# Vision layer: gray edges, layer norm, RWKV attention, top-1 expert feed-forward

A Trainium2 kernel in raw Bass, and a series of changes to it. Each change is traced through the code, then its result is given.

The kernel runs 32 image pairs through six stages (`LOAD` to `FFN`), one stage per step, so that step n works on pair n - stage in each stage, and `at.has(stage)` drops a stage that has no pair. The Tensor engine fills eight PSUM banks that the stages share; the Scalar engine evacuates banks and evaluates the activations, the Vector engine does the statistics, scans and elementwise work, and the sync queue moves planes and results. In the second normalisation, `transpose_normed2` fills banks 4 and 7, the Scalar engine copies them to `normed2_t`, and `route_logits` and `first_layer` read that copy. Semaphores alone order the engines: producers increment them, and consumers wait for counts that, within the steps, `at.count` or `at.dma_count` derives.

## The inputs

The reference program's inputs, by name, type and shape:

~~~text
x: float32 [64, 3, 256, 256]
L0_tok_scharr: float32 [2, 1, 3, 3]
L0_attn_w: float32 [256]
L0_attn_u: float32 [256]
L0_attn_time_mix_k: float32 [1, 1, 256]
L0_attn_time_mix_v: float32 [1, 1, 256]
L0_attn_time_mix_r: float32 [1, 1, 256]
L0_attn_Wk: float32 [256, 256]
L0_attn_Wv: float32 [256, 256]
L0_attn_Wr: float32 [256, 256]
L0_attn_Wo: float32 [256, 256]
L0_ffn_Wg: float32 [8, 256]
L0_ffn_ln_scale: float32 [8, 256]
L0_ffn_ln_bias: float32 [8, 256]
L0_ffn_W1: float32 [8, 256, 64]
L0_ffn_b1: float32 [8, 64]
L0_ffn_W2: float32 [8, 64, 256]
L0_ffn_b2: float32 [8, 256]
~~~

## The kernel

This version passes the check below. Parts that the changes do not touch are left out, as marked.

~~~python
import concourse.bass as bass
from concourse import mybir
from contextlib import ExitStack
F32 = mybir.dt.float32
F32R = mybir.dt.float32r
BF16 = mybir.dt.bfloat16
ALU = mybir.AluOpType
ACT = mybir.ActivationFunctionType
AXIS_X = mybir.AxisListType.X
GRAY_WEIGHTS = (0.2989, 0.587, 0.114)
LN_EPS = 1e-5
NEVER = -1e38
BONUS_CAP = 40.0
MASK_OUT = -float(2 ** 40)
LOAD, GRAY, EDGE, WKV, PROJ, FFN = range(6)
UNROLL = 4
SETUP_PARAMS, SETUP_CONV = 7, 7
SETUP_PROJECTIONS, SETUP_EXPERTS, SETUP_ALL = 11, 20, 23
CLEARED_B2, CLEARED_IDENT, CLEARED_TAPS, CLEARED_MASK = 1, 3, 7, 17
class Step:
    def __init__(self, j, u, pairs):
        self.j, self.u, self.pairs = j, u, pairs
    def first(self):
        return isinstance(self.j, int) and UNROLL * self.j + self.u == 0
    def has(self, stage):
        return not isinstance(self.j, int) or 0 <= UNROLL * self.j + self.u - stage < self.pairs
    def buf(self, stage, n=2):
        return (self.u - stage) % n
    def count(self, stage, per_pair, k, back=0):
        v = self.j * (UNROLL * per_pair) + (per_pair * (self.u - stage - back) + k)
        return min(max(0, v), per_pair * self.pairs) if isinstance(v, int) else v
    def dma_count(self, stage, dmas, n=2, back=0):
        v = self.j * (UNROLL // n * 16 * dmas) + 16 * dmas * ((self.u - stage - back) // n + 1)
        return max(0, v) if isinstance(v, int) else v
def vision_layer(nc, x, scharr, w, u, time_mix_k, time_mix_v, time_mix_r, Wk, Wv, Wr, Wo,
                 Wg, ln_scale, ln_bias, W1, b1, W2, b2, out):
    B, NCOL, T, D = x.shape
    E, _, H = W1.shape
    P = 128
    PAIRS = B // 2
    HALF = T // P
    CH = D // P
    NB = HALF * 2
    NM = E * H // P
    assert T == 256 and D == 256 and NCOL == 3 and E == 8 and E * H == 512
    assert PAIRS % UNROLL == 0 and PAIRS // UNROLL >= 2
    ROW_W, ROW_U, ROW_TM = 0, 2, (4, 6, 8)
    ROW_SCALE, ROW_BIAS, ROW_B1 = 10, 10 + E * CH, 10 + 2 * E * CH
    ROWS = ROW_B1 + NM
    ROW_TILE = 32
    TILES = T // ROW_TILE
    PITCH = D + 2
    IMAGE = (T + 2) * PITCH
    TAPS = 3 * ROW_TILE + 6
    X_DMAS = 10
    x_planes = x.rearrange("n c h w -> (n c) h w")
    gray_dram = nc.dram_tensor("gray_dram", [2, 2, T + 2, PITCH], F32).ap()
    with ExitStack() as ctx:
        def sb(name, shape, dt=F32):
            return ctx.enter_context(nc.sbuf_tensor(name, shape, dt))
        def sem(name):
            return ctx.enter_context(nc.semaphore(name))
# ... lines 63 to 77 left out
        fresh = sb("fresh", [P, NB, T + 1])
        decay = sb("decay", [P, NB, T + 1])
        bonus = sb("bonus", [P, NB, T])
        den = sb("den", [P, NB, T])
        abs_a = sb("abs_a", [P, HALF, 2 * D])
        rwkv = sb("rwkv", [P, NB, T])
        resid = [sb(f"resid{i}", [P, NB, D]) for i in range(4)]
        normed2 = sb("normed2", [P, NB, D])
        normed2_t = sb("normed2_t", [P, CH, 2, T])
        route = sb("route", [P, NB, P], BF16)
        route_t = sb("route_t", [P, 2, T], BF16)
        hidden = sb("hidden", [P, NM, 2, T])
        stats = [sb(f"stats{i}", [P, NB, 6]) for i in range(2)]
        moments = [sb(f"moments{i}", [P, NB, 2]) for i in range(2)]
        log_var = [sb(f"log_var{i}", [P, NB]) for i in range(2)]
        rstd = [sb(f"rstd{i}", [P, NB]) for i in range(2)]
        neg_shift = sb("neg_shift", [P, NB])
        best = sb("best", [P, NB])
        rank = sb("rank", [P, NB, E])
        best_rank = sb("best_rank", [P, NB])
        ident = sb("ident", [P, P])
        ident_bf = sb("ident_bf", [P, P], BF16)
        taps = sb("taps", [P, 3, ROW_TILE])
        conv_w = sb("conv_w", [P, 2, ROW_TILE])
        params = sb("params", [P, ROWS])
        w_t = [sb(f"w_{n}_t", [P, CH, D]) for n in "kvro"]
        wg_t = sb("wg_t", [P, CH, ROW_TILE])
        logits_t = sb("logits_t", [P, P])
        w1_t = sb("w1_t", [P, CH, E * H])
        b1_full = sb("b1_full", [P, NM])
        w2_sb = sb("w2_sb", [P, NM, D])
        b2_parts = sb("b2_parts", [P, D], BF16)
        mask_rows = sb("mask_rows", [P, E * H], BF16)
        exp_w = sb("exp_w", [P, CH])
        neg_exp_w = sb("neg_exp_w", [P, CH])
        cap_less_u = sb("cap_less_u", [P, CH])
        cap = sb("cap", [P, 1])
        eps = sb("eps", [P, 2])
        descending = sb("descending", [P, E])
        scharr_dj = sb("scharr_dj", [P, 6])
        w_raw = [(gate, bonus)[i // 2][:, 2 * (i % 2):2 * (i % 2) + 2, :] for i in range(4)]
        wg_raw = edge[3][0:E, 0, :]
        params_raw = edge[3][0:ROWS, 1, 0:P]
        b2_raw = edge[3][:, 2, :]
        b2_rest = edge[3][:, 3, :]
        b2_mid = den_state[:, 0, 0:128].bitcast(BF16)
        w1_raw = hidden[:, 0:2, :, :].rearrange("p a b c -> p a (b c)")
        bank = [ctx.enter_context(nc.psum_tensor(f"bank{i}", [P, 512], F32)) for i in range(8)]
        BANK_EDGE, BANK_WO, BANK_K, BANK_V, BANK_R = (3, 5, 1, 2), (0, 1), (7, 1), (4, 1), (3, 2)
        BANK_HIDDEN, BANK_NORMED2, BANK_Y, BANK_NORMED = (4, 6, 7, 5), (4, 7), (3, 0), (7, 4)
        BANK_LOGITS_T, BANK_LOGITS, BANK_ROUTE, BANK_W = 6, 4, 5, (4, 6, 7, 0)
        logits = bank[BANK_LOGITS][:, 0:P].rearrange("p (b e) -> p b e", b=NB)[:, :, 0:E]
        route_ps = bank[BANK_ROUTE][:, 0:256].bitcast(BF16)
        params_ps, wg_ps, b1_ps = bank[0][:, 0:ROWS], bank[6][:, 0:CH * E], bank[6][:, 64:64 + NM * E]
        planes_in = [sem(f"planes_in{i}") for i in range(2)]
        s_params_in, s_scharr_dj_in, s_borders = sem("params_in"), sem("scharr_dj_in"), sem("borders")
        s_wo_in = sem("wo_in")
        s_w_in, s_wg_in, s_w1_in, s_w2_in = sem("w_in"), sem("wg_in"), sem("w1_in"), sem("w2_in")
        s_b2_in = sem("b2_in")
        s_cleared, s_built = sem("cleared"), sem("built")
        s_dve_setup, s_act_setup, s_pe_setup = sem("dve_setup"), sem("act_setup"), sem("pe_setup")
        gray_out = [sem(f"gray_out{i}") for i in range(2)]
        s_rows_loaded = sem("rows_loaded")
        stored = [sem(f"stored{i}") for i in range(4)]
        s_red_blue, s_gray = sem("red_blue"), sem("gray_done")
        s_edge_ps, s_abs, s_edge = sem("edge_ps"), sem("abs"), sem("edge_done")
        s_stats, s_moments, s_log_var, s_rstd = [[sem(f"{n}{i}") for i in range(2)] for n in (
            "stats", "moments", "log_var", "rstd")]
        s_shift, s_normed, s_normed_ps, s_normed_t = sem("shift"), sem("normed"), sem("normed_ps"), sem("normed_t")
        s_diff, s_mix_k, s_mix_v, s_mix_r = sem("diff"), sem("mix_k"), sem("mix_v"), sem("mix_r")
        s_k_ps, s_v_ps, s_r_ps, s_v, s_gate = sem("k_ps"), sem("v_ps"), sem("r_ps"), sem("v"), sem("gate")
        s_max, s_gap, s_fresh_arg, s_decay_arg, s_cap_arg, s_fresh, s_bonus = [sem(n) for n in (
            "max_done", "gap_done", "fresh_arg", "decay_arg", "cap_arg", "fresh_done", "bonus_done")]
        s_den_state, s_den, s_fresh_v, s_num_state = [sem(n) for n in (
            "den_state_done", "den_done", "fresh_v_done", "num_state_done")]
        s_log_den, s_recip, s_bonus_v, s_num, s_gated, s_rwkv = [sem(n) for n in (
            "log_den", "recip", "bonus_v", "num", "gated", "rwkv_done")]
        s_wo_ps, s_resid = sem("wo_ps"), sem("resid_done")
        s_normed2, s_normed2_ps, s_normed2_t = sem("normed2_done"), sem("normed2_ps"), sem("normed2_t_done")
        s_logits_ps, s_logits_t, s_logits = sem("logits_ps"), sem("logits_t_done"), sem("logits_done")
        s_best, s_hits, s_ranked, s_best_rank, s_route, s_route_ps, s_route_t = [sem(n) for n in (
            "best_done", "hits", "ranked", "best_rank_done", "route", "route_ps", "route_t")]
        s_hidden_ps, s_masked, s_hidden, s_y_ps, s_result = [sem(n) for n in (
            "hidden_ps", "masked", "hidden_done", "y_ps", "result_done")]
        def wait(eng, semaphore, value):
            if not isinstance(value, int) or value > 0:
                eng.wait_ge(semaphore, value)
        def run_steps(eng, step, setup_before={}):
            for i in range(UNROLL):
# ... lines 167 to 180 left out
        def _(sp):
            def load_planes(j, c, buf):
                for half in range(HALF):
                    first = j * (UNROLL * 6) + 6 * c
                    src = x_planes[bass.ds(first, 6), half * P:(half + 1) * P, :]
                    sp.dma_start(planes[buf][:, 2 * half:2 * half + 2, :, :].rearrange("p i c w -> p (i c) w"),
                                 src.rearrange("n p w -> p n w")).then_inc(planes_in[buf], 16)
# ... lines 188 to 222 left out
            def step(at):
                if at.has(LOAD) and not at.first():
                    wait(sp, s_gray, at.count(LOAD, 1, 1, back=2))
                    load_planes(at.j, at.u, at.buf(LOAD))
                if at.has(GRAY):
                    b = at.buf(GRAY)
                    wait(sp, s_gray, at.count(GRAY, 1, 1))
                    for half in range(HALF):
                        if half == 1:
                            wait(sp, s_edge_ps, at.count(GRAY, 4, 4, back=1))
                        dst = gray_dram[b, :, 1 + half * P:1 + (half + 1) * P, :].rearrange("i p w -> p i w")
                        sp.dma_start(dst, gray[:, 2 * half:2 * half + 2, :]).then_inc(gray_out[b], 16)
# ... lines 235 to 247 left out
                if at.has(FFN):
                    b = at.buf(FFN, 4)
                    for half in range(HALF):
                        wait(sp, s_result, at.count(FFN, 2, half + 1))
                        first = at.j * (UNROLL * 2) + 2 * (at.u - FFN)
                        dst = out[bass.ds(first, 2), half * P:(half + 1) * P, :].rearrange("n p w -> p n w")
                        sp.dma_start(dst, resid[b][:, 2 * half:2 * half + 2, :]).then_inc(stored[b], 16)
            run_steps(sp, step, {2: load_later_weights})
            for i in range(4):
# ... lines 257 to 305 left out
        def _(dve):
            own = [0]
            def done(ins):
                own[0] += 1
                ins.then_inc(s_dve_setup, 1)
                dve.wait_ge(s_dve_setup, own[0])
# ... lines 312 to 327 left out
            dve.wait_ge(s_pe_setup, 1)
            done(dve.tensor_copy(params[:, :], params_ps))
            assert own[0] == SETUP_CONV
            def setup_projections():
                dve.tensor_scalar(cap_less_u[:, :], params[:, ROW_U:ROW_U + CH], -1.0, BONUS_CAP,
                                  ALU.mult, ALU.add)
                dve.wait_ge(s_act_setup, 1)
                done(dve.tensor_scalar(neg_exp_w[:, :], exp_w[:, :], -1.0, None, ALU.mult))
                dve.wait_ge(s_pe_setup, 2)
                for i in range(3):
                    scale_weights(i, 1.0)
                assert own[0] == SETUP_PROJECTIONS
            def setup_first():
                setup_projections()
                setup_experts()
            def scale_weights(i, scale):
                done(dve.tensor_scalar(w_t[i][:, :, :].rearrange("p a d -> p (a d)"), bank[BANK_W[i]][:, :],
                                       scale, None, ALU.mult))
            def setup_output_projection():
                dve.wait_ge(s_pe_setup, 3)
                scale_weights(3, 0.5)
                done(dve.tensor_copy(wg_t[:, :, 0:E], wg_ps.rearrange("p (c e) -> p c e", c=CH)))
                for m in range(NM):
                    for i in range(2):
                        rows = slice(64 * i, 64 * i + 64)
                        col = m * E + 2 * m + i
                        ins = dve.tensor_tensor(b1_full[rows, m:m + 1], b1_ps[rows, col:col + 1],
                                                params[rows, ROW_B1 + m:ROW_B1 + m + 1], ALU.add)
                done(ins)
                assert own[0] == SETUP_ALL
            def setup_experts():
                dve.wait_ge(s_w1_in, 32)
                for ct in range(CH):
                    cols = params[:, ROW_SCALE + ct:ROW_BIAS:CH]
                    done(dve.tensor_tensor(w1_t[:, ct, :].rearrange("p (e h) -> p e h", e=E),
                                           w1_raw[:, ct, :].rearrange("p (e h) -> p e h", e=E),
                                           cols.unsqueeze(2).to_broadcast([P, E, H]), ALU.mult))
                dve.wait_ge(s_b2_in, 48)
                b2_high = b2_parts[:, :]
                done(dve.tensor_copy(b2_mid, b2_raw))
                done(dve.tensor_tensor(b2_rest, b2_raw, b2_mid, ALU.subtract))
                done(dve.tensor_copy(b2_high[0:E, :], b2_mid[0:E, :]))
                done(dve.tensor_copy(b2_mid, b2_rest))
                done(dve.tensor_copy(b2_high[32:32 + E, :], b2_mid[32:32 + E, :]))
                done(dve.tensor_tensor(b2_rest, b2_rest, b2_mid, ALU.subtract))
                done(dve.tensor_copy(b2_high[64:64 + E, :], b2_rest[64:64 + E, :]))
                assert own[0] == SETUP_EXPERTS
            def gray_of(at):
                if not at.has(GRAY):
                    return
                b = at.buf(GRAY)
                wait(dve, planes_in[b], at.dma_count(GRAY, HALF))
                wait(dve, gray_out[1 - b], at.dma_count(GRAY, HALF, back=1))
                dve.scalar_tensor_tensor(out=gray[:, :, 1:D + 1], in0=planes[b][:, :, 0, :],
                                         scalar=GRAY_WEIGHTS[0] / GRAY_WEIGHTS[2], in1=planes[b][:, :, 2, :],
# ... lines 383 to 387 left out
            def edge_sum(half, at):
                if not at.has(EDGE):
                    return
                wait(dve, s_abs, at.count(EDGE, 4, 2 * half + 2))
                hh = edge[at.buf(EDGE, 4)][:, 2 * half:2 * half + 2, :].rearrange("p i w -> p (i w)")
                dve.tensor_tensor(hh, hh, abs_a[:, half, :], ALU.add).then_inc(s_edge, 1)
            def edge_stats(at):
                if not at.has(EDGE):
                    return
                wait(dve, s_edge, at.count(EDGE, 2, 2))
                for b in range(NB):
                    ins = dve.bn_stats(stats[0][:, b, :], edge[at.buf(EDGE, 4)][:, b, :])
                ins.then_inc(s_stats[0], 1)
            def resid_stats(at):
                if not at.has(PROJ):
                    return
                wait(dve, s_resid, at.count(PROJ, 2, 2))
                for b in range(NB):
                    ins = dve.bn_stats(stats[1][:, b, :], resid[at.buf(PROJ, 4)][:, b, :])
                ins.then_inc(s_stats[1], 1)
            def aggregate(i, stage, at):
                if not at.has(stage):
                    return
                for b in range(NB):
                    ins = dve.bn_aggr(moments[i][:, b, :], stats[i][:, b, :])
                ins.then_inc(s_moments[i], 1)
            def edge_shift(at):
                if not at.has(EDGE):
                    return
                wait(dve, s_rstd[0], at.count(EDGE, 1, 1))
                dve.scalar_tensor_tensor(out=neg_shift[:, :], in0=moments[0][:, :, 0], scalar=-1.0,
                                         in1=rstd[0][:, :], op0=ALU.mult, op1=ALU.mult).then_inc(s_shift, 1)
            def step_difference(at):
                if not at.has(EDGE):
                    return
                wait(dve, s_normed_t, at.count(EDGE, 2, 2))
                dve.tensor_tensor(step_diff[:, :, :], normed_t[:, :, 1:T + 1], normed_t[:, :, 0:T],
                                  ALU.subtract).then_inc(s_diff, 1)
            def mix(i, stage, mix_done, at):
                if not at.has(stage):
# ... lines 428 to 446 left out
            def gap_of(ct, at):
                if not at.has(WKV):
                    return
                wait(dve, s_max, at.count(WKV, 2, 1 + ct))
                dve.tensor_tensor(gap[:, 2 * ct:2 * ct + 2, :], pair_view(bank[BANK_K[ct]]),
                                  max_state[:, 2 * ct:2 * ct + 2, 0:T], ALU.subtract).then_inc(s_gap, 1)
            def den_scan(at):
                if not at.has(WKV):
                    return
                wait(dve, s_fresh, at.count(WKV, 1, 1))
                dve.tensor_tensor_scan(flat(den_state), flat(decay), flat(fresh), 0.0,
                                       ALU.mult, ALU.add).then_inc(s_den_state, 1)
            def fresh_values(at):
                if not at.has(WKV):
                    return
                wait(dve, s_v, at.count(WKV, 2, 2))
                wait(dve, s_den_state, at.count(WKV, 1, 1))
                dve.tensor_tensor(fresh[:, :, 1:T + 1], fresh[:, :, 1:T + 1], v_sb[:, :, :],
                                  ALU.mult).then_inc(s_fresh_v, 1)
            def denominator(at):
                if not at.has(WKV):
                    return
                wait(dve, s_bonus, at.count(WKV, 1, 1))
                dve.tensor_tensor(den[:, :, :], bonus[:, :, :], den_state[:, :, 0:T], ALU.add).then_inc(s_den, 1)
            def num_scan(at):
                if not at.has(WKV):
                    return
                wait(dve, s_fresh_v, at.count(WKV, 1, 1))
                dve.tensor_tensor_scan(flat(num_state), flat(decay), flat(fresh), 0.0,
                                       ALU.mult, ALU.add).then_inc(s_num_state, 1)
            def bonus_values(at):
                if not at.has(WKV):
                    return
                wait(dve, s_den, at.count(WKV, 1, 1))
                dve.tensor_tensor(bonus[:, :, :], bonus[:, :, :], v_sb[:, :, :], ALU.mult).then_inc(s_bonus_v, 1)
            def numerator(at):
                if not at.has(WKV):
                    return
                wait(dve, s_bonus_v, at.count(WKV, 1, 1))
                dve.tensor_tensor(bonus[:, :, :], bonus[:, :, :], num_state[:, :, 0:T], ALU.add).then_inc(s_num, 1)
            def gate_numerator(at):
                if not at.has(WKV):
                    return
                wait(dve, s_gate, at.count(WKV, 2, 2))
                wait(dve, s_num, at.count(WKV, 1, 1))
                dve.scalar_tensor_tensor(out=bonus[:, :, :], in0=gate[:, :, :], scalar=1.0, in1=bonus[:, :, :],
                                         op0=ALU.add, op1=ALU.mult).then_inc(s_gated, 1)
            def gated_wkv(at):
                if not at.has(PROJ):
                    return
                wait(dve, s_gated, at.count(PROJ, 1, 1))
                wait(dve, s_recip, at.count(PROJ, 1, 1))
                dve.tensor_tensor(rwkv[:, :, :], bonus[:, :, :], den[:, :, :], ALU.mult).then_inc(s_rwkv, 1)
            def residual(half, at):
# ... lines 501 to 503 left out
                if half == 0:
                    wait(dve, stored[b], at.dma_count(PROJ, HALF, n=4, back=4))
                wait(dve, s_wo_ps, at.count(PROJ, 2, half + 1))
                dve.tensor_tensor(resid[b][:, 2 * half:2 * half + 2, :], pair_view(bank[BANK_WO[half]]),
                                  edge[b][:, 2 * half:2 * half + 2, :], ALU.add).then_inc(s_resid, 1)
            def normalise2(at):
                if not at.has(PROJ):
                    return
                wait(dve, s_rstd[1], at.count(PROJ, 1, 1))
                for b in range(NB):
                    ins = dve.tensor_scalar(normed2[:, b, :], resid[at.buf(PROJ, 4)][:, b, :],
                                            moments[1][:, b, 0:1], rstd[1][:, b:b + 1], ALU.subtract, ALU.mult)
                ins.then_inc(s_normed2, 1)
            def best_logit(at):
                if not at.has(PROJ):
                    return
                wait(dve, s_logits, at.count(PROJ, 1, 1))
                dve.tensor_reduce(best[:, :], logits, AXIS_X, ALU.max).then_inc(s_best, 1)
            def best_hits(at):
                if not at.has(FFN):
                    return
                wait(dve, s_best, at.count(FFN, 1, 1))
                dve.tensor_tensor(rank[:, :, :], logits, best[:, :].unsqueeze(2).to_broadcast([P, NB, E]),
                                  ALU.is_equal).then_inc(s_hits, 1)
            def rank_hits(at):
                if not at.has(FFN):
                    return
                wait(dve, s_hits, at.count(FFN, 1, 1))
                dve.tensor_tensor(rank[:, :, :], rank[:, :, :], descending[:, :].unsqueeze(1).to_broadcast([P, NB, E]),
                                  ALU.mult).then_inc(s_ranked, 1)
            def first_hit(at):
                if not at.has(FFN):
                    return
                wait(dve, s_ranked, at.count(FFN, 1, 1))
                dve.tensor_reduce(best_rank[:, :], rank[:, :, :], AXIS_X, ALU.max).then_inc(s_best_rank, 1)
            def route_of(at):
                if not at.has(FFN):
                    return
                wait(dve, s_best_rank, at.count(FFN, 1, 1))
                groups = route[:, :, :].rearrange("p b (g e) -> p b g e", g=4)
                dve.tensor_tensor(groups[:, :, :, 0:E], rank[:, :, :].unsqueeze(2).to_broadcast([P, NB, 4, E]),
                                  best_rank[:, :].unsqueeze(2).unsqueeze(3).to_broadcast([P, NB, 4, E]),
                                  ALU.is_equal).then_inc(s_route, 1)
            def result(half, at):
                if not at.has(FFN):
                    return
                total = resid[at.buf(FFN, 4)][:, 2 * half:2 * half + 2, :]
                wait(dve, s_y_ps, at.count(FFN, 2, half + 1))
                dve.tensor_tensor(total, pair_view(bank[BANK_Y[half]]), total, ALU.add).then_inc(s_result, 1)
            def step(at):
                mix(1, WKV, s_mix_v, at)
# ... lines 555 to 572 left out
                edge_stats(at)
                if at.has(EDGE):
                    wait(dve, s_stats[0], at.count(EDGE, 1, 1))
                mix(2, WKV, s_mix_r, at)
                aggregate(0, EDGE, at)
                den_scan(at)
                normalise2(at)
                fresh_values(at)
                edge_shift(at)
                denominator(at)
                num_scan(at)
                bonus_values(at)
                result(0, at)
                numerator(at)
                step_difference(at)
                gate_numerator(at)
                mix(0, EDGE, s_mix_k, at)
                result(1, at)
                best_logit(at)
            def flat(t):
                return t[:, :, :].rearrange("p s t -> p (s t)")
            def pair_view(ps):
                return ps[:, :].rearrange("p (i w) -> p i w", i=2)
            run_steps(dve, step, {2: setup_first, 3: setup_output_projection})
        @block.scalar
        def _(act):
            act.wait_ge(s_dve_setup, SETUP_PARAMS)
            act.activation(exp_w[:, :], params[:, ROW_W:ROW_W + CH], ACT.Exp).then_inc(s_act_setup, 1)
            def log_denominator(at):
                if not at.has(PROJ):
                    return
                wait(act, s_den, at.count(PROJ, 1, 1))
                act.activation(den[:, :, :], den[:, :, :], ACT.Ln).then_inc(s_log_den, 1)
            def reciprocal(at):
                if not at.has(PROJ):
                    return
                wait(act, s_log_den, at.count(PROJ, 1, 1))
                act.activation(den[:, :, :], den[:, :, :], ACT.Exp, scale=-1.0).then_inc(s_recip, 1)
            def absolute(n, at):
                if not at.has(EDGE):
                    return
                half, c = divmod(n, 2)
                total = edge[at.buf(EDGE, 4)][:, 2 * half:2 * half + 2, :].rearrange("p i w -> p (i w)")
                wait(act, s_edge_ps, at.count(EDGE, 4, n + 1))
                act.activation((abs_a[:, half, :], total)[c], bank[BANK_EDGE[n]][:, :], ACT.Abs).then_inc(s_abs, 1)
            def copy_v(ct, at):
                if not at.has(WKV):
                    return
                wait(act, s_v_ps, at.count(WKV, 2, 1 + ct))
                act.activation(v_sb[:, 2 * ct:2 * ct + 2, :], pair_view(bank[BANK_V[ct]]), ACT.Copy).then_inc(s_v, 1)
            def fresh_arg(at):
                if not at.has(WKV):
                    return
                for ct in range(CH):
                    seg = slice(2 * ct, 2 * ct + 2)
                    ins = act.activation(fresh[:, seg, 1:T + 1], gap[:, seg, :], ACT.Relu,
                                         bias=neg_exp_w[:, ct:ct + 1], scale=-1.0)
                ins.then_inc(s_fresh_arg, 1)
            def decay_arg(at):
                if not at.has(WKV):
                    return
                for ct in range(CH):
                    seg = slice(2 * ct, 2 * ct + 2)
                    wait(act, s_gap, at.count(WKV, 2, 1 + ct))
                    ins = act.activation(decay[:, seg, 1:T + 1], gap[:, seg, :], ACT.Relu, bias=exp_w[:, ct:ct + 1])
                ins.then_inc(s_decay_arg, 1)
            def decay_of(at):
                if not at.has(WKV):
                    return
                wait(act, s_decay_arg, at.count(WKV, 1, 1))
                act.activation(decay[:, :, 1:T + 1], decay[:, :, 1:T + 1], ACT.Exp, scale=-1.0)
            def fresh_of(at):
                if not at.has(WKV):
                    return
                wait(act, s_fresh_arg, at.count(WKV, 1, 1))
                act.activation(fresh[:, :, 1:T + 1], fresh[:, :, 1:T + 1], ACT.Exp, scale=-1.0).then_inc(s_fresh, 1)
            def bonus_arg(at):
                if not at.has(WKV):
                    return
                for ct in range(CH):
                    seg = slice(2 * ct, 2 * ct + 2)
                    ins = act.activation(bonus[:, seg, :], gap[:, seg, :], ACT.Relu,
                                         bias=cap_less_u[:, ct:ct + 1], scale=-1.0)
                ins.then_inc(s_cap_arg, 1)
            def bonus_of(at):
                if not at.has(WKV):
                    return
                wait(act, s_cap_arg, at.count(WKV, 1, 1))
                act.activation(bonus[:, :, :], bonus[:, :, :], ACT.Exp, bias=cap[:, :], scale=-1.0).then_inc(s_bonus, 1)
# ... lines 662 to 669 left out
            def copy_route(at):
                if not at.has(FFN):
                    return
                wait(act, s_route_ps, at.count(FFN, 1, 1))
                act.activation(route_t[:, :, :].rearrange("p i t -> p (i t)"), route_ps, ACT.Copy).then_inc(s_route_t, 1)
            def gelu(m, at):
                if not at.has(FFN):
                    return
                if m == 0:
                    wait(act, s_masked, at.count(FFN, 1, 1))
                wait(act, s_hidden_ps, at.count(FFN, 4, m + 1))
                act.activation(hidden[:, m, :, :], pair_view(bank[BANK_HIDDEN[m]]), ACT.Gelu,
                               bias=b1_full[:, m:m + 1]).then_inc(s_hidden, 1)
            def gate_of(ct, at):
                if not at.has(WKV):
                    return
                wait(act, s_r_ps, at.count(WKV, 2, 1 + ct))
                act.activation(gate[:, 2 * ct:2 * ct + 2, :], pair_view(bank[BANK_R[ct]]), ACT.Tanh, scale=0.5
                               ).then_inc(s_gate, 1)
            def normalise(at):
                if not at.has(EDGE):
                    return
                wait(act, s_shift, at.count(EDGE, 1, 1))
                for b in range(NB):
                    ins = act.activation(normed[:, b, :], edge[at.buf(EDGE, 4)][:, b, :], ACT.Identity,
                                         bias=neg_shift[:, b:b + 1], scale=rstd[0][:, b:b + 1])
                ins.then_inc(s_normed, 1)
            def copy_normed2(ct, at):
                if not at.has(PROJ):
                    return
                wait(act, s_normed2_ps, at.count(PROJ, 2, ct + 1))
                act.activation(normed2_t[:, ct, :, :], pair_view(bank[BANK_NORMED2[ct]]), ACT.Copy
                               ).then_inc(s_normed2_t, 1)
            def copy_normed(ct, at):
                if not at.has(EDGE):
                    return
                wait(act, s_normed_ps, at.count(EDGE, 2, ct + 1))
                act.activation(normed_t[:, 2 * ct:2 * ct + 2, 1:T + 1], pair_view(bank[BANK_NORMED[ct]]),
                               ACT.Copy).then_inc(s_normed_t, 1)
            def copy_logits(at):
                if not at.has(PROJ):
                    return
                wait(act, s_logits_ps, at.count(PROJ, 1, 1))
                act.activation(logits_t[:, :], bank[BANK_LOGITS_T][:, 0:P], ACT.Copy).then_inc(s_logits_t, 1)
            def step(at):
                if at.u == 0:
# ... lines 716 to 728 left out
                bonus_arg(at)
                reciprocal_std(1, PROJ, at)
                bonus_of(at)
                copy_v(1, at)
                reciprocal_std(0, EDGE, at)
                for m in range(NM):
                    gelu(m, at)
                gate_of(0, at)
                normalise(at)
                copy_normed2(0, at)
                copy_normed2(1, at)
                copy_normed(0, at)
                copy_normed(1, at)
                gate_of(1, at)
                if at.has(WKV):
                    act.preload_act_table_set("natural_log_exp_and_others")
                copy_logits(at)
            def pair_view(ps):
                return ps[:, :].rearrange("p (i w) -> p i w", i=2)
            act.wait_ge(s_dve_setup, SETUP_CONV)
            run_steps(act, step, {3: lambda: act.wait_ge(s_dve_setup, SETUP_PROJECTIONS)})
        @block.tensor
        def _(pe):
            def transposed_weights(i):
                for ct in range(CH):
                    for dt in range(CH):
                        ins = pe.transpose(bank[BANK_W[i]][:, ct * D + dt * P:ct * D + (dt + 1) * P],
                                           w_raw[i][:, dt, ct * P:(ct + 1) * P], ident[:, :])
                return ins
# ... lines 758 to 765 left out
            def before_projections():
                pe.wait_ge(s_dve_setup, SETUP_PROJECTIONS)
                pe.wait_ge(s_wo_in, 16)
                transposed_weights(3)
# ... lines 770 to 778 left out
            def before_experts():
                pe.wait_ge(s_w2_in, 16)
                pe.wait_ge(s_cleared, CLEARED_MASK)
            def convolve(n, at):
# ... lines 783 to 785 left out
                if n == 0:
                    wait(pe, s_rows_loaded, at.count(EDGE, 16 * X_DMAS, 16 * X_DMAS))
                    wait(pe, s_result, at.count(EDGE, 2, 1, back=4))
                for q in range(4):
                    rows = rows_in[0:TAPS, 4 * half + q, :, :].rearrange("p i w -> p (i w)")
# ... lines 791 to 793 left out
            def project(i, ct, ps, ps_done):
                for kt in range(CH):
                    ins = pe.matmul(ps[:, :], w_t[i][:, kt, ct * P:(ct + 1) * P],
                                    mixed[i][:, 2 * kt:2 * kt + 2, :].rearrange("p i t -> p (i t)"),
                                    start=(kt == 0), stop=(kt == CH - 1))
                ins.then_inc(ps_done, 1)
            def project_k(ct, at):
                if not at.has(WKV):
                    return
                if ct == 0:
                    wait(pe, s_mix_k, at.count(WKV, 1, 1))
                else:
                    wait(pe, s_abs, at.count(WKV, 4, 3, back=-1))
                project(0, ct, bank[BANK_K[ct]], s_k_ps)
            def project_v(ct, at):
                if not at.has(WKV):
                    return
                if ct == 0:
                    wait(pe, s_mix_v, at.count(WKV, 1, 1))
                    wait(pe, s_hits, at.count(WKV, 1, 1, back=2))
                else:
                    wait(pe, s_gap, at.count(WKV, 2, 2))
                    wait(pe, s_resid, at.count(WKV, 2, 2, back=1))
                project(1, ct, bank[BANK_V[ct]], s_v_ps)
            def project_r(ct, at):
                if not at.has(WKV):
                    return
                if ct == 0:
                    wait(pe, s_mix_r, at.count(WKV, 1, 1))
                else:
                    wait(pe, s_abs, at.count(WKV, 4, 4, back=-1))
                project(2, ct, bank[BANK_R[ct]], s_r_ps)
            def output_projection(half, at):
                if not at.has(PROJ):
# ... lines 828 to 830 left out
                else:
                    wait(pe, s_gap, at.count(PROJ, 2, 2, back=-1))
                for i in range(2):
                    for kt in range(CH):
                        ins = pe.matmul(bank[BANK_WO[half]][:, i * D:(i + 1) * D],
                                        rwkv[:, 2 * kt + i, half * P:(half + 1) * P], w_t[3][:, kt, :],
                                        start=(kt == 0), stop=(kt == CH - 1))
                ins.then_inc(s_wo_ps, 1)
            def transpose_route(at):
# ... lines 840 to 843 left out
                    for half in range(HALF):
                        col = i * T + half * P
                        ins = pe.transpose(route_ps[:, col:col + P], route[:, 2 * half + i, :], ident_bf[:, :])
                ins.then_inc(s_route_ps, 1)
            def first_layer(m, at):
                if not at.has(FFN):
                    return
                if m == 0:
                    wait(pe, s_v, at.count(FFN, 2, 1, back=-2))
                for kt in range(CH):
                    ins = pe.matmul(bank[BANK_HIDDEN[m]][:, :], w1_t[:, kt, m * P:(m + 1) * P],
                                    normed2_t[:, kt, :, :].rearrange("p i t -> p (i t)"),
                                    start=(kt == 0 and m < NM - 1), stop=(kt == CH - 1 and m == NM - 1))
                ins.then_inc(s_hidden_ps, 1)
            def mask_out(at):
                if not at.has(FFN):
                    return
                wait(pe, s_route_t, at.count(FFN, 1, 1))
                for m in range(NM):
                    rows = slice(32 * m, 32 * (m + 1))
                    ins = pe.matmul(bank[BANK_HIDDEN[m]][:, :], mask_rows[rows, m * P:(m + 1) * P],
                                    route_t[rows, :, :].rearrange("p i t -> p (i t)"),
                                    start=(m == NM - 1), stop=(m < NM - 1))
                ins.then_inc(s_masked, 1)
            def transposed(src, ps, ct):
                for i in range(2):
                    for half in range(HALF):
                        col = i * T + half * P
                        ins = pe.transpose(ps[:, col:col + P], src[:, 2 * half + i, ct * P:(ct + 1) * P], ident[:, :])
                return ins
            def transpose_normed2(ct, at):
                if not at.has(PROJ):
                    return
                if ct == 0:
                    wait(pe, s_hidden, at.count(PROJ, 4, 1, back=1))
                    wait(pe, s_normed2, at.count(PROJ, 1, 1))
                else:
                    wait(pe, s_hidden, at.count(PROJ, 4, 3, back=1))
                transposed(normed2, bank[BANK_NORMED2[ct]], ct).then_inc(s_normed2_ps, 1)
            def transpose_normed(ct, at):
                if not at.has(EDGE):
                    return
                if ct == 0:
                    wait(pe, s_normed2_t, at.count(EDGE, 2, 2, back=2))
                    wait(pe, s_normed, at.count(EDGE, 1, 1))
                transposed(normed, bank[BANK_NORMED[ct]], ct).then_inc(s_normed_ps, 1)
            def route_logits(at):
                if not at.has(PROJ):
                    return
                wait(pe, s_normed2_t, at.count(PROJ, 2, 2))
                for kt in range(CH):
                    for half in range(HALF):
                        for i in range(2):
                            q = 2 * half + i
                            ins = pe.matmul(bank[BANK_LOGITS_T][32 * q:32 * (q + 1), 0:P], wg_t[:, kt, :],
                                            normed2_t[:, kt, i, half * P:(half + 1) * P],
                                            start=(kt == 0), stop=(kt == CH - 1))
                ins.then_inc(s_logits_ps, 1)
            def transpose_logits(at):
                if not at.has(FFN):
                    return
                wait(pe, s_logits_t, at.count(FFN, 1, 1))
                pe.transpose(bank[BANK_LOGITS][:, 0:P], logits_t[:, :], ident[:, :]).then_inc(s_logits, 1)
            def second_layer(half, at):
                if not at.has(FFN):
                    return
                if half == 0:
                    wait(pe, s_gate, at.count(FFN, 2, 1, back=-2))
                    wait(pe, s_hidden, at.count(FFN, 4, 4))
                for i in range(2):
                    ps = bank[BANK_Y[half]][:, i * D:(i + 1) * D]
                    rows = slice(half * P, (half + 1) * P)
                    for m in range(NM):
                        pe.matmul(ps, hidden[:, m, i, rows], w2_sb[:, m, :], start=(m == 0), stop=False)
                    ins = pe.matmul(ps, route_t[:, i, rows], b2_parts[:, :], start=False, stop=True)
                ins.then_inc(s_y_ps, 1)
            def step(at):
# ... lines 921 to 945 left out
                second_layer(1, at)
            run_steps(pe, step, {3: before_projections, 4: lambda: pe.wait_ge(s_dve_setup, SETUP_ALL),
                                 5: before_experts})
_INS = ['x', 'L0_tok_scharr', 'L0_attn_w', 'L0_attn_u', 'L0_attn_time_mix_k', 'L0_attn_time_mix_v',
        'L0_attn_time_mix_r', 'L0_attn_Wk', 'L0_attn_Wv', 'L0_attn_Wr', 'L0_attn_Wo', 'L0_ffn_Wg',
        'L0_ffn_ln_scale', 'L0_ffn_ln_bias', 'L0_ffn_W1', 'L0_ffn_b1', 'L0_ffn_W2', 'L0_ffn_b2']
_OUTS = [((64, 256, 256), 'float32')]
def kernel(**inputs):
# ... lines 954 to 959 left out
    for name in _INS:
        a = _np.ascontiguousarray(inputs[name])
        arrays[f"in_{name}_dram"] = a
        args.append(nc.dram_tensor(f"in_{name}_dram", a.shape, _mybir.dt.from_np(a.dtype), kind="ExternalInput").ap())
    for i, (shape, dtype) in enumerate(_OUTS):
        dt = _mybir.dt.from_np(_np.dtype(dtype))
        args.append(nc.dram_tensor(f"out_{i}_dram", shape, dt, kind="ExternalOutput").ap())
# ... lines 967 to 971 left out
~~~

## The check

Each version is built for the chip and then run in the instruction-level simulator with its race detector on. The run must end, and the outputs must be finite and agree with the reference within bounds. A version can fail by a data race (a PSUM bank conflict among them), a semaphore race, a deadlock, NaN or inf, wrong values, a read of memory that it has not written, or a refusal by the build. The simulator fills memory that was never written with NaN and refuses most reads of bytes that still belong to an earlier tile.

## Change 1, to the kernel above

~~~diff
--- before.py
+++ after.py
@@ -15,7 +15,7 @@
 LOAD, GRAY, EDGE, WKV, PROJ, FFN = range(6)
 UNROLL = 4
 SETUP_PARAMS, SETUP_CONV = 7, 7
-SETUP_PROJECTIONS, SETUP_EXPERTS, SETUP_ALL = 11, 20, 23
+SETUP_PROJECTIONS, SETUP_EXPERTS, SETUP_ALL = 11, 22, 25
 CLEARED_B2, CLEARED_IDENT, CLEARED_TAPS, CLEARED_MASK = 1, 3, 7, 17
 class Step:
     def __init__(self, j, u, pairs):
@@ -84,6 +84,7 @@
         resid = [sb(f"resid{i}", [P, NB, D]) for i in range(4)]
         normed2 = sb("normed2", [P, NB, D])
         normed2_t = sb("normed2_t", [P, CH, 2, T])
+        normed2_hi, normed2_lo = [sb(f"normed2_{n}", [P, CH, 2, T], F32R) for n in ("hi", "lo")]
         route = sb("route", [P, NB, P], BF16)
         route_t = sb("route_t", [P, 2, T], BF16)
         hidden = sb("hidden", [P, NM, 2, T])
@@ -103,7 +104,7 @@
         w_t = [sb(f"w_{n}_t", [P, CH, D]) for n in "kvro"]
         wg_t = sb("wg_t", [P, CH, ROW_TILE])
         logits_t = sb("logits_t", [P, P])
-        w1_t = sb("w1_t", [P, CH, E * H])
+        w1_hi, w1_lo = [sb(f"w1_{n}", [P, CH, E * H], F32R) for n in ("hi", "lo")]
         b1_full = sb("b1_full", [P, NM])
         w2_sb = sb("w2_sb", [P, NM, D])
         b2_parts = sb("b2_parts", [P, D], BF16)
@@ -121,6 +122,7 @@
         b2_raw = edge[3][:, 2, :]
         b2_rest = edge[3][:, 3, :]
         b2_mid = den_state[:, 0, 0:128].bitcast(BF16)
+        w1_scaled = resid[0][:, :, :].rearrange("p (a b) d -> p a (b d)", a=CH)
         w1_raw = hidden[:, 0:2, :, :].rearrange("p a b c -> p a (b c)")
         bank = [ctx.enter_context(nc.psum_tensor(f"bank{i}", [P, 512], F32)) for i in range(8)]
         BANK_EDGE, BANK_WO, BANK_K, BANK_V, BANK_R = (3, 5, 1, 2), (0, 1), (7, 1), (4, 1), (3, 2)
@@ -154,6 +156,7 @@
             "log_den", "recip", "bonus_v", "num", "gated", "rwkv_done")]
         s_wo_ps, s_resid = sem("wo_ps"), sem("resid_done")
         s_normed2, s_normed2_ps, s_normed2_t = sem("normed2_done"), sem("normed2_ps"), sem("normed2_t_done")
+        s_normed2_hi, s_normed2_lo = sem("normed2_hi_done"), sem("normed2_lo_done")
         s_logits_ps, s_logits_t, s_logits = sem("logits_ps"), sem("logits_t_done"), sem("logits_done")
         s_best, s_hits, s_ranked, s_best_rank, s_route, s_route_ps, s_route_t = [sem(n) for n in (
             "best_done", "hits", "ranked", "best_rank_done", "route", "route_ps", "route_t")]
@@ -359,9 +362,11 @@
                 dve.wait_ge(s_w1_in, 32)
                 for ct in range(CH):
                     cols = params[:, ROW_SCALE + ct:ROW_BIAS:CH]
-                    done(dve.tensor_tensor(w1_t[:, ct, :].rearrange("p (e h) -> p e h", e=E),
+                    done(dve.tensor_tensor(w1_scaled[:, ct, :].rearrange("p (e h) -> p e h", e=E),
                                            w1_raw[:, ct, :].rearrange("p (e h) -> p e h", e=E),
                                            cols.unsqueeze(2).to_broadcast([P, E, H]), ALU.mult))
+                done(dve.tensor_copy(w1_hi[:, :, :], w1_scaled))
+                done(dve.tensor_tensor(w1_lo[:, :, :], w1_scaled, w1_hi[:, :, :].bitcast(F32), ALU.subtract))
                 dve.wait_ge(s_b2_in, 48)
                 b2_high = b2_parts[:, :]
                 done(dve.tensor_copy(b2_mid, b2_raw))
@@ -514,6 +519,12 @@
                     ins = dve.tensor_scalar(normed2[:, b, :], resid[at.buf(PROJ, 4)][:, b, :],
                                             moments[1][:, b, 0:1], rstd[1][:, b:b + 1], ALU.subtract, ALU.mult)
                 ins.then_inc(s_normed2, 1)
+            def normed2_low(ct, at):
+                if not at.has(PROJ):
+                    return
+                wait(dve, s_normed2_hi, at.count(PROJ, 2, ct + 1))
+                dve.tensor_tensor(normed2_lo[:, ct, :, :], pair_view(bank[BANK_NORMED2[ct]]),
+                                  normed2_hi[:, ct, :, :].bitcast(F32), ALU.subtract).then_inc(s_normed2_lo, 1)
             def best_logit(at):
                 if not at.has(PROJ):
                     return
@@ -581,6 +592,8 @@
                 edge_shift(at)
                 denominator(at)
                 num_scan(at)
+                normed2_low(0, at)
+                normed2_low(1, at)
                 bonus_values(at)
                 result(0, at)
                 numerator(at)
@@ -697,9 +710,14 @@
             def copy_normed2(ct, at):
                 if not at.has(PROJ):
                     return
-                wait(act, s_normed2_ps, at.count(PROJ, 2, ct + 1))
                 act.activation(normed2_t[:, ct, :, :], pair_view(bank[BANK_NORMED2[ct]]), ACT.Copy
                                ).then_inc(s_normed2_t, 1)
+            def copy_normed2_high(ct, at):
+                if not at.has(PROJ):
+                    return
+                wait(act, s_normed2_ps, at.count(PROJ, 2, ct + 1))
+                act.activation(normed2_hi[:, ct, :, :], pair_view(bank[BANK_NORMED2[ct]]), ACT.Copy
+                               ).then_inc(s_normed2_hi, 1)
             def copy_normed(ct, at):
                 if not at.has(EDGE):
                     return
@@ -735,7 +753,9 @@
                     gelu(m, at)
                 gate_of(0, at)
                 normalise(at)
+                copy_normed2_high(0, at)
                 copy_normed2(0, at)
+                copy_normed2_high(1, at)
                 copy_normed2(1, at)
                 copy_normed(0, at)
                 copy_normed(1, at)
@@ -850,10 +870,13 @@
                     return
                 if m == 0:
                     wait(pe, s_v, at.count(FFN, 2, 1, back=-2))
+                    wait(pe, s_normed2_lo, at.count(FFN, 2, 2))
                 for kt in range(CH):
-                    ins = pe.matmul(bank[BANK_HIDDEN[m]][:, :], w1_t[:, kt, m * P:(m + 1) * P],
-                                    normed2_t[:, kt, :, :].rearrange("p i t -> p (i t)"),
-                                    start=(kt == 0 and m < NM - 1), stop=(kt == CH - 1 and m == NM - 1))
+                    for n, (weights, part) in enumerate(((w1_hi, normed2_hi), (w1_lo, normed2_hi), (w1_hi, normed2_lo))):
+                        ins = pe.matmul(bank[BANK_HIDDEN[m]][:, :], weights[:, kt, m * P:(m + 1) * P],
+                                        part[:, kt, :, :].rearrange("p i t -> p (i t)"),
+                                        start=(kt == 0 and n == 0 and m < NM - 1),
+                                        stop=(kt == CH - 1 and n == 2 and m == NM - 1))
                 ins.then_inc(s_hidden_ps, 1)
             def mask_out(at):
                 if not at.has(FFN):
@@ -885,6 +908,7 @@
                     return
                 if ct == 0:
                     wait(pe, s_normed2_t, at.count(EDGE, 2, 2, back=2))
+                    wait(pe, s_normed2_lo, at.count(EDGE, 2, 2, back=2))
                     wait(pe, s_normed, at.count(EDGE, 1, 1))
                 transposed(normed, bank[BANK_NORMED[ct]], ct).then_inc(s_normed_ps, 1)
             def route_logits(at):
~~~

The change splits the first-layer operands into F32R high and low parts, accumulates three products per `kt`, and has `normed2_low` subtract on the Vector engine after `s_normed2_hi`. Two things are to be checked: whether `copy_normed2` and `normed2_low` are kept from accessing one PSUM bank at the same time, and whether `normed2_low` has read `bank[4]` before `transpose_logits` rewrites it in every step.

The Scalar engine issues `copy_normed2_high(0, at)` and then `copy_normed2(0, at)`. `BANK_NORMED2` is (4, 7), so both read all of `bank[4]`. The first brings `s_normed2_hi` to 1 for pair 0, and `normed2_low(0, at)` waits for that 1 before it reads `bank[4]`. The second has no wait of its own and increments `s_normed2_t`, on which `normed2_low` does not wait. So the second Scalar read and the Vector read of one bank are free to overlap. The Trainium skill's page "PSUM — Partial Sum Buffer" counts read against read in one bank and quadrant as a collision that returns wrong data.

`transpose_logits` waits on `s_logits_t`, which derives through `route_logits` from `s_normed2_t` and not from `s_normed2_lo`. `transpose_normed` waits on `s_normed2_lo`, but only behind `if not at.has(EDGE):`, so pairs 30 and 31 of 32 lack that wait. This second fault belongs to the last steps; the two reads of `bank[4]` already meet in pair 0.

Verdict: it fails with a data race.

Result: the version failed with a data race.

~~~text
PsumBankConflict: PSUM bank conflict (core 0): DVE READ(bank4) and the earlier Activation READ(bank4) both use PSUM bank 4, partitions 0-31, and nothing orders them: the earlier instruction is Activation instruction #66 and engine DVE is only synchronized with Activation instructions through #65. Two engines may not access one 2048-byte PSUM bank within the same 32-partition quadrant at the same time, reads included and whether or not their bytes overlap (here partitions 0-127 on Activation and 0-127 on DVE): the bank is one single-ported RAM per partition and the hardware does not arbitrate. On trn2 the NEFF runs to completion and NRT reports TRAINIUM_NC_ERROR_TYPE_PSUM_COLLISION (NRT_EXEC_COMPLETED_WITH_ERR, code 1004), a colliding read can return corrupted data and a colliding Activation or DVE write is mostly dropped; measured for every pairing of a PE write, an Activation read or write and a DVE read or write in one block, clean across quadrants and across banks. Order the two with a semaphore wait, or put them on different banks. (neuron-cc's scheduler fences such pairs, in a pass concourse does not run; Tile serializes the accesses to each PSUM bank.)
[cut]
~~~

## Change 2, to the kernel above

This one passes the check and is taken as given; a later change starts from it.

~~~diff
--- before.py
+++ after.py
@@ -154,6 +154,7 @@
             "log_den", "recip", "bonus_v", "num", "gated", "rwkv_done")]
         s_wo_ps, s_resid = sem("wo_ps"), sem("resid_done")
         s_normed2, s_normed2_ps, s_normed2_t = sem("normed2_done"), sem("normed2_ps"), sem("normed2_t_done")
+        s_normed2_hi, s_normed2_lo = sem("normed2_hi_done"), sem("normed2_lo_done")
         s_logits_ps, s_logits_t, s_logits = sem("logits_ps"), sem("logits_t_done"), sem("logits_done")
         s_best, s_hits, s_ranked, s_best_rank, s_route, s_route_ps, s_route_t = [sem(n) for n in (
             "best_done", "hits", "ranked", "best_rank_done", "route", "route_ps", "route_t")]
~~~

## Change 3, on top of change 2

~~~diff
--- before.py
+++ after.py
@@ -15,7 +15,7 @@
 LOAD, GRAY, EDGE, WKV, PROJ, FFN = range(6)
 UNROLL = 4
 SETUP_PARAMS, SETUP_CONV = 7, 7
-SETUP_PROJECTIONS, SETUP_EXPERTS, SETUP_ALL = 11, 20, 23
+SETUP_PROJECTIONS, SETUP_EXPERTS, SETUP_ALL = 11, 22, 25
 CLEARED_B2, CLEARED_IDENT, CLEARED_TAPS, CLEARED_MASK = 1, 3, 7, 17
 class Step:
     def __init__(self, j, u, pairs):
@@ -84,6 +84,7 @@
         resid = [sb(f"resid{i}", [P, NB, D]) for i in range(4)]
         normed2 = sb("normed2", [P, NB, D])
         normed2_t = sb("normed2_t", [P, CH, 2, T])
+        normed2_hi, normed2_lo = [sb(f"normed2_{n}", [P, CH, 2, T], F32R) for n in ("hi", "lo")]
         route = sb("route", [P, NB, P], BF16)
         route_t = sb("route_t", [P, 2, T], BF16)
         hidden = sb("hidden", [P, NM, 2, T])
@@ -103,7 +104,7 @@
         w_t = [sb(f"w_{n}_t", [P, CH, D]) for n in "kvro"]
         wg_t = sb("wg_t", [P, CH, ROW_TILE])
         logits_t = sb("logits_t", [P, P])
-        w1_t = sb("w1_t", [P, CH, E * H])
+        w1_hi, w1_lo = [sb(f"w1_{n}", [P, CH, E * H], F32R) for n in ("hi", "lo")]
         b1_full = sb("b1_full", [P, NM])
         w2_sb = sb("w2_sb", [P, NM, D])
         b2_parts = sb("b2_parts", [P, D], BF16)
@@ -121,6 +122,7 @@
         b2_raw = edge[3][:, 2, :]
         b2_rest = edge[3][:, 3, :]
         b2_mid = den_state[:, 0, 0:128].bitcast(BF16)
+        w1_scaled = resid[0][:, :, :].rearrange("p (a b) d -> p a (b d)", a=CH)
         w1_raw = hidden[:, 0:2, :, :].rearrange("p a b c -> p a (b c)")
         bank = [ctx.enter_context(nc.psum_tensor(f"bank{i}", [P, 512], F32)) for i in range(8)]
         BANK_EDGE, BANK_WO, BANK_K, BANK_V, BANK_R = (3, 5, 1, 2), (0, 1), (7, 1), (4, 1), (3, 2)
@@ -360,9 +362,11 @@
                 dve.wait_ge(s_w1_in, 32)
                 for ct in range(CH):
                     cols = params[:, ROW_SCALE + ct:ROW_BIAS:CH]
-                    done(dve.tensor_tensor(w1_t[:, ct, :].rearrange("p (e h) -> p e h", e=E),
+                    done(dve.tensor_tensor(w1_scaled[:, ct, :].rearrange("p (e h) -> p e h", e=E),
                                            w1_raw[:, ct, :].rearrange("p (e h) -> p e h", e=E),
                                            cols.unsqueeze(2).to_broadcast([P, E, H]), ALU.mult))
+                done(dve.tensor_copy(w1_hi[:, :, :], w1_scaled))
+                done(dve.tensor_tensor(w1_lo[:, :, :], w1_scaled, w1_hi[:, :, :].bitcast(F32), ALU.subtract))
                 dve.wait_ge(s_b2_in, 48)
                 b2_high = b2_parts[:, :]
                 done(dve.tensor_copy(b2_mid, b2_raw))
@@ -515,6 +519,12 @@
                     ins = dve.tensor_scalar(normed2[:, b, :], resid[at.buf(PROJ, 4)][:, b, :],
                                             moments[1][:, b, 0:1], rstd[1][:, b:b + 1], ALU.subtract, ALU.mult)
                 ins.then_inc(s_normed2, 1)
+            def normed2_low(ct, at):
+                if not at.has(PROJ):
+                    return
+                wait(dve, s_normed2_t, at.count(PROJ, 2, ct + 1))
+                dve.tensor_tensor(normed2_lo[:, ct, :, :], pair_view(bank[BANK_NORMED2[ct]]),
+                                  normed2_hi[:, ct, :, :].bitcast(F32), ALU.subtract).then_inc(s_normed2_lo, 1)
             def best_logit(at):
                 if not at.has(PROJ):
                     return
@@ -582,6 +592,8 @@
                 edge_shift(at)
                 denominator(at)
                 num_scan(at)
+                normed2_low(0, at)
+                normed2_low(1, at)
                 bonus_values(at)
                 result(0, at)
                 numerator(at)
@@ -698,9 +710,13 @@
             def copy_normed2(ct, at):
                 if not at.has(PROJ):
                     return
-                wait(act, s_normed2_ps, at.count(PROJ, 2, ct + 1))
                 act.activation(normed2_t[:, ct, :, :], pair_view(bank[BANK_NORMED2[ct]]), ACT.Copy
                                ).then_inc(s_normed2_t, 1)
+            def copy_normed2_high(ct, at):
+                if not at.has(PROJ):
+                    return
+                wait(act, s_normed2_ps, at.count(PROJ, 2, ct + 1))
+                act.activation(normed2_hi[:, ct, :, :], pair_view(bank[BANK_NORMED2[ct]]), ACT.Copy)
             def copy_normed(ct, at):
                 if not at.has(EDGE):
                     return
@@ -736,7 +752,9 @@
                     gelu(m, at)
                 gate_of(0, at)
                 normalise(at)
+                copy_normed2_high(0, at)
                 copy_normed2(0, at)
+                copy_normed2_high(1, at)
                 copy_normed2(1, at)
                 copy_normed(0, at)
                 copy_normed(1, at)
@@ -851,10 +869,13 @@
                     return
                 if m == 0:
                     wait(pe, s_v, at.count(FFN, 2, 1, back=-2))
+                    wait(pe, s_normed2_lo, at.count(FFN, 2, 2))
                 for kt in range(CH):
-                    ins = pe.matmul(bank[BANK_HIDDEN[m]][:, :], w1_t[:, kt, m * P:(m + 1) * P],
-                                    normed2_t[:, kt, :, :].rearrange("p i t -> p (i t)"),
-                                    start=(kt == 0 and m < NM - 1), stop=(kt == CH - 1 and m == NM - 1))
+                    for n, (weights, part) in enumerate(((w1_hi, normed2_hi), (w1_lo, normed2_hi), (w1_hi, normed2_lo))):
+                        ins = pe.matmul(bank[BANK_HIDDEN[m]][:, :], weights[:, kt, m * P:(m + 1) * P],
+                                        part[:, kt, :, :].rearrange("p i t -> p (i t)"),
+                                        start=(kt == 0 and n == 0 and m < NM - 1),
+                                        stop=(kt == CH - 1 and n == 2 and m == NM - 1))
                 ins.then_inc(s_hidden_ps, 1)
             def mask_out(at):
                 if not at.has(FFN):
@@ -886,6 +907,7 @@
                     return
                 if ct == 0:
                     wait(pe, s_normed2_t, at.count(EDGE, 2, 2, back=2))
+                    wait(pe, s_normed2_lo, at.count(EDGE, 2, 2, back=2))
                     wait(pe, s_normed, at.count(EDGE, 1, 1))
                 transposed(normed, bank[BANK_NORMED[ct]], ct).then_inc(s_normed_ps, 1)
             def route_logits(at):
@@ -903,6 +925,7 @@
             def transpose_logits(at):
                 if not at.has(FFN):
                     return
+                wait(pe, s_normed2_lo, at.count(FFN, 2, 1))
                 wait(pe, s_logits_t, at.count(FFN, 1, 1))
                 pe.transpose(bank[BANK_LOGITS][:, 0:P], logits_t[:, :], ident[:, :]).then_inc(s_logits, 1)
             def second_layer(half, at):
~~~

The change splits the first-layer operands into F32R high and low parts, accumulates three products per `kt`, and has `normed2_low` subtract after `s_normed2_t`. Two things are to be checked: whether reaching the `s_normed2_t` count means that `copy_normed2_high` has written its half of `normed2_hi`, and whether every writer of `bank[4]` and `bank[7]` is held until `normed2_low` has read them.

The Scalar engine issues `copy_normed2_high(ct, at)` right before `copy_normed2(ct, at)`, and only the latter increments `s_normed2_t`. For pair p it gives 2p+1 with ct 0 and 2p+2 with ct 1, the values for which `normed2_low` waits. ScalarE's queue is strict FIFO, as the Trainium skill's page "PSUM — Partial Sum Buffer" states, so each count follows the write of that half of `normed2_hi` and both Scalar reads of its bank.

`normed2_low` reads banks 4 and 7 in step p+4, counting `UNROLL * j + u`. There `transpose_normed`, which needs `s_normed2_t` 2p+2, also needs `s_normed2_lo` 2p+2 before it writes banks 7 and 4. In step p+5 `transpose_logits` waits for 2p+1 before it writes `bank[4]`, even when `EDGE` has ended. `project_v(0, at)` follows it, because its `s_hits` comes from those logits. `project_k(0, at)` writes `bank[7]` for pair p+2, whose `transpose_normed` has already waited. `first_layer` waits for 2p+2 before writing either bank; `mask_out` adds to what it started there, and `transpose_normed2` of pair p+1 waits through `s_hidden` for `gelu` of pair p, which follows both. Each writer is held.

Verdict: it passes the check.

Result: the version passed the check.

## Change 4, on top of change 3

~~~diff
--- before.py
+++ after.py
@@ -156,7 +156,7 @@
             "log_den", "recip", "bonus_v", "num", "gated", "rwkv_done")]
         s_wo_ps, s_resid = sem("wo_ps"), sem("resid_done")
         s_normed2, s_normed2_ps, s_normed2_t = sem("normed2_done"), sem("normed2_ps"), sem("normed2_t_done")
-        s_normed2_hi, s_normed2_lo = sem("normed2_hi_done"), sem("normed2_lo_done")
+        s_normed2_lo = sem("normed2_lo_done")
         s_logits_ps, s_logits_t, s_logits = sem("logits_ps"), sem("logits_t_done"), sem("logits_done")
         s_best, s_hits, s_ranked, s_best_rank, s_route, s_route_ps, s_route_t = [sem(n) for n in (
             "best_done", "hits", "ranked", "best_rank_done", "route", "route_ps", "route_t")]
@@ -753,8 +753,8 @@
                 gate_of(0, at)
                 normalise(at)
                 copy_normed2_high(0, at)
+                copy_normed2_high(1, at)
                 copy_normed2(0, at)
-                copy_normed2_high(1, at)
                 copy_normed2(1, at)
                 copy_normed(0, at)
                 copy_normed(1, at)
~~~

The change drops the semaphore `s_normed2_hi` and issues both `copy_normed2_high` calls before both `copy_normed2` calls on the Scalar engine. Two things are to be checked: whether the `s_normed2_ps` wait in `copy_normed2_high(1, at)` can be met without anything that `copy_normed2(0, at)` releases, and whether each `s_normed2_t` count still orders `normed2_low` after both Scalar reads of its bank.

`copy_normed2_high(1, at)` waits for `s_normed2_ps` 2p+2, the increment of `transpose_normed2(1, at)`. That transpose waits for `s_hidden` 4(p-1)+3, which `gelu(2, at)` gives; `transpose_normed2(0, at)` waits for `s_hidden` 4(p-1)+1 and `s_normed2` p+1. Every `gelu` stands before the copies on the Scalar engine, and `normalise2` stands before `normed2_low` on the Vector engine. `copy_normed2(0, at)` releases `s_normed2_t` 2p+1, for which `normed2_low(0, at)` waits. On the Tensor engine `route_logits` and `transpose_normed` wait for 2p+2, which already requires the second transpose, so they stand behind it. The wait is met without `copy_normed2(0, at)`.

The order is now high 0, high 1, copy 0, copy 1. ScalarE's queue is strict FIFO (the Trainium skill, "TensorE: Matmul & The Clock Gate"), so 2p+1 follows both Scalar reads of `bank[4]`, and 2p+2 both of `bank[7]`. While `normed2_low(0, at)` reads `bank[4]`, `copy_normed2(1, at)` reads the other bank. No remaining line names `s_normed2_hi`.

Verdict: it passes the check.

Result: the version passed the check.

## Change 5, on top of change 3

~~~diff
--- before.py
+++ after.py
@@ -156,7 +156,7 @@
             "log_den", "recip", "bonus_v", "num", "gated", "rwkv_done")]
         s_wo_ps, s_resid = sem("wo_ps"), sem("resid_done")
         s_normed2, s_normed2_ps, s_normed2_t = sem("normed2_done"), sem("normed2_ps"), sem("normed2_t_done")
-        s_normed2_hi, s_normed2_lo = sem("normed2_hi_done"), sem("normed2_lo_done")
+        s_normed2_lo = sem("normed2_lo_done")
         s_logits_ps, s_logits_t, s_logits = sem("logits_ps"), sem("logits_t_done"), sem("logits_done")
         s_best, s_hits, s_ranked, s_best_rank, s_route, s_route_ps, s_route_t = [sem(n) for n in (
             "best_done", "hits", "ranked", "best_rank_done", "route", "route_ps", "route_t")]
@@ -925,7 +925,6 @@
             def transpose_logits(at):
                 if not at.has(FFN):
                     return
-                wait(pe, s_normed2_lo, at.count(FFN, 2, 1))
                 wait(pe, s_logits_t, at.count(FFN, 1, 1))
                 pe.transpose(bank[BANK_LOGITS][:, 0:P], logits_t[:, :], ident[:, :]).then_inc(s_logits, 1)
             def second_layer(half, at):
~~~

The change drops the semaphore `s_normed2_hi` and removes the wait on `s_normed2_lo` from `transpose_logits`. Two things are to be checked: whether no remaining line refers to `s_normed2_hi`, and whether the remaining waits order `transpose_logits`, which writes `bank[4]`, after the read of that bank by `normed2_low(0, at)` in every step, the last ones included.

In the version it starts from, `copy_normed2_high` increments nothing and `normed2_low` waits on `s_normed2_t`, so only the declaration names `s_normed2_hi`. Dropping it leaves no reference open.

Count steps as `UNROLL * j + u`. Pair p has `normed2_low(0, at)` in step p+4 and `transpose_logits` in step p+5. The transpose waits on `s_logits_t`, which descends through `copy_logits` and `route_logits` from `s_normed2_t`: the counter that starts the Vector read, not one that ends it. `first_layer` waits on `s_normed2_lo`, but the Tensor engine issues it behind the transpose in each step.

`transpose_normed` waits in step p+4 for `s_normed2_lo` 2p+2, but only where `EDGE` has pair p+2. `PAIRS` is 32, so pairs 0 to 29 are covered. For pair 30 `at.has(EDGE)` is false. `normed2_low(0, at)` starts at `s_normed2_t` 61, behind `num_scan`, while the Tensor engine passes `s_logits_t` 31 and writes `bank[4]`. A write and a read of one bank collide.

Verdict: it fails with a data race.

Result: the version failed with a data race.

~~~text
PsumBankConflict: PSUM bank conflict (core 0): PE WRITE(bank4) and the earlier DVE READ(bank4) both use PSUM bank 4, partitions 0-31, and nothing orders them: the earlier instruction is DVE instruction #1823 and engine PE is only synchronized with DVE instructions through #1819. Two engines may not access one 2048-byte PSUM bank within the same 32-partition quadrant at the same time, reads included and whether or not their bytes overlap (here partitions 0-127 on DVE and 0-127 on PE): the bank is one single-ported RAM per partition and the hardware does not arbitrate. On trn2 the NEFF runs to completion and NRT reports TRAINIUM_NC_ERROR_TYPE_PSUM_COLLISION (NRT_EXEC_COMPLETED_WITH_ERR, code 1004), a colliding read can return corrupted data and a colliding Activation or DVE write is mostly dropped; measured for every pairing of a PE write, an Activation read or write and a DVE read or write in one block, clean across quadrants and across banks. Order the two with a semaphore wait, or put them on different banks. (neuron-cc's scheduler fences such pairs, in a pass concourse does not run; Tile serializes the accesses to each PSUM bank.)
[cut]
~~~

## Change 6, on top of change 3

~~~diff
--- before.py
+++ after.py
@@ -522,7 +522,7 @@
             def normed2_low(ct, at):
                 if not at.has(PROJ):
                     return
-                wait(dve, s_normed2_t, at.count(PROJ, 2, ct + 1))
+                wait(dve, s_normed2_hi, at.count(PROJ, 2, ct + 1))
                 dve.tensor_tensor(normed2_lo[:, ct, :, :], pair_view(bank[BANK_NORMED2[ct]]),
                                   normed2_hi[:, ct, :, :].bitcast(F32), ALU.subtract).then_inc(s_normed2_lo, 1)
             def best_logit(at):
@@ -716,7 +716,8 @@
                 if not at.has(PROJ):
                     return
                 wait(act, s_normed2_ps, at.count(PROJ, 2, ct + 1))
-                act.activation(normed2_hi[:, ct, :, :], pair_view(bank[BANK_NORMED2[ct]]), ACT.Copy)
+                act.activation(normed2_hi[:, ct, :, :], pair_view(bank[BANK_NORMED2[ct]]), ACT.Copy
+                               ).then_inc(s_normed2_hi, 1)
             def copy_normed(ct, at):
                 if not at.has(EDGE):
                     return
@@ -753,8 +754,8 @@
                 gate_of(0, at)
                 normalise(at)
                 copy_normed2_high(0, at)
+                copy_normed2_high(1, at)
                 copy_normed2(0, at)
-                copy_normed2_high(1, at)
                 copy_normed2(1, at)
                 copy_normed(0, at)
                 copy_normed(1, at)
~~~

The change makes `copy_normed2_high` increment `s_normed2_hi`, makes `normed2_low` wait on it instead of `s_normed2_t`, and issues both high copies before both `copy_normed2` calls. Two things are to be checked: whether `copy_normed2` and `normed2_low` are kept from accessing one PSUM bank at the same time, and whether writers of `bank[4]` and `bank[7]` wait for both of those readers.

`BANK_NORMED2` is (4, 7). For pair 0 `copy_normed2_high(0, at)` reads `bank[4]` and brings `s_normed2_hi` to 1; `normed2_low(0, at)` waits for that 1 and then reads `bank[4]`. The Scalar engine goes on to `copy_normed2_high(1, at)` on `bank[7]`, and then `copy_normed2(0, at)` reads `bank[4]` a second time. That call has no wait of its own, and it increments `s_normed2_t`, which `normed2_low` no longer awaits. The call in between belongs to the Scalar queue and does not hold back `normed2_low(0, at)`, so either read can begin while the other runs. Two engines reading one bank and quadrant together collide, and the reads return wrong data.

Before writing banks 7 and 4, `transpose_normed` waits for both `s_normed2_t` and `s_normed2_lo` at 2p+2. `transpose_logits` waits for `s_normed2_lo` 2p+1 and for `s_logits_t`, which follows `s_normed2_t` 2p+2 through `route_logits`. These writers are held for both readers; the two readers are not held from each other.

Verdict: it fails with a data race.

Result: the version failed with a data race.

~~~text
PsumBankConflict: PSUM bank conflict (core 0): DVE READ(bank4) and the earlier Activation READ(bank4) both use PSUM bank 4, partitions 0-31, and nothing orders them: the earlier instruction is Activation instruction #67 and engine DVE is only synchronized with Activation instructions through #65. Two engines may not access one 2048-byte PSUM bank within the same 32-partition quadrant at the same time, reads included and whether or not their bytes overlap (here partitions 0-127 on Activation and 0-127 on DVE): the bank is one single-ported RAM per partition and the hardware does not arbitrate. On trn2 the NEFF runs to completion and NRT reports TRAINIUM_NC_ERROR_TYPE_PSUM_COLLISION (NRT_EXEC_COMPLETED_WITH_ERR, code 1004), a colliding read can return corrupted data and a colliding Activation or DVE write is mostly dropped; measured for every pairing of a PE write, an Activation read or write and a DVE read or write in one block, clean across quadrants and across banks. Order the two with a semaphore wait, or put them on different banks. (neuron-cc's scheduler fences such pairs, in a pass concourse does not run; Tile serializes the accesses to each PSUM bank.)
[cut]
~~~
